# A change to a kernel

A Trainium2 kernel in raw Bass. Each change is traced through the code before it is run; then its result is given, and at the end why.

## The inputs

From the reference program:

~~~python
kernel_name = 'mk_vit_tower_cls_d2_tok_img512_r4_6244b1'
~~~

The reference program's inputs, by name, type and shape:

~~~text
x: float32 [32, 3, 64, 64]
cls_tok: float32 [1, 1, 128]
L0_tok_W: float32 [128, 768]
L0_tok_b: float32 [128]
L0_attn_wq: complex64 [8, 16, 16]
L0_attn_wk: complex64 [8, 16, 16]
L0_attn_wv: complex64 [8, 16, 16]
L0_attn_w1: complex64 [128, 128]
L0_attn_w2: complex64 [128, 128]
L0_attn_gn_scale: float32 [128]
L0_attn_gn_bias: float32 [128]
L0_ffn_gate_w: float32 [8, 128]
L0_ffn_gate_b: float32 [8]
L0_ffn_sw1: float32 [2, 512, 128]
L0_ffn_sb1: float32 [2, 512]
L0_ffn_sw2: float32 [2, 128, 512]
L0_ffn_sb2: float32 [2, 128]
L0_ffn_rw1: float32 [8, 512, 128]
L0_ffn_rb1: float32 [8, 512]
L0_ffn_rw2: float32 [8, 128, 512]
L0_ffn_rb2: float32 [8, 128]
L1_attn_w_qkv: float32 [128, 1536]
L1_attn_b_qkv: float32 [1536]
L1_attn_th1: float32 [8, 8]
L1_attn_th2: float32 [8, 8]
L1_attn_w_out: float32 [512, 128]
L1_attn_b_out: float32 [128]
L1_ffn_Wg: float32 [128, 32]
L1_ffn_W1: float32 [32, 128, 128]
L1_ffn_b1: float32 [32, 128]
L1_ffn_W2: float32 [32, 128, 128]
L1_ffn_b2: float32 [32, 128]
~~~

## The kernel

This version passes the check below. Parts that the changes do not touch are left out, as marked.

~~~python
from contextlib import ExitStack
import numpy as np
import concourse.bass as bass
from concourse import mybir
F32 = mybir.dt.float32
I32 = mybir.dt.int32
U32 = mybir.dt.uint32
F32R = mybir.dt.float32r
BF16 = mybir.dt.bfloat16
ALU = mybir.AluOpType
ACT = mybir.ActivationFunctionType
AX = mybir.AxisListType
B, S, D = 32, 17, 128
T = B * S
IMGS = 7
GT = IMGS * S
G = -(-T // GT)
KC = 6
H, E16 = 8, 16
EA, FF, FC = 10, 512, 4
NS = 2
ER = EA - NS
BS = 128
NB = (2 * T + ER * (BS - 1)) // BS
QUADS = NB // 4
ROOMS = 44 * BS
RING = 3
WRING = 7
WIDE = FF + FC + FC * D
SHARED_BANKS = (6, 7, 2, 3, 6)
DH = 64
HALF = T // 2
HC = 4
EM = 32
CAP = int(np.ceil(1.25 * 2 * T / EM))
SLOTS = CAP + CAP % 2
CHUNK = 8
QS = EM // CHUNK
CW = CHUNK * SLOTS
ROOM = 64
PAIR = 2 * ROOM
FAR = 64
TURN_BANK = (5, 0, 5, 0)
FILL_BANK = (7, None, 0, 2)
VG_BANKS = (5, 6, 7, 5, 6)
RSQRT_SEED = 0x5F3759DF
V_BANKS = (4, 7, 3, 6)
EPS = 1e-5
def rows(g):
    return min(GT, T - g * GT)
def cols(g):
    return slice(g * GT, g * GT + rows(g))
def build(nc, dram, out):
    with ExitStack() as ctx:
        def sb(name, shape, dt=F32):
            return ctx.enter_context(nc.sbuf_tensor(name, shape, dt))
        def sb_in(scope, name, shape, dt=F32):
            return scope.enter_context(nc.sbuf_tensor(name, shape, dt))
        def sem(name):
            return ctx.enter_context(nc.semaphore(name))
        ps = ctx.enter_context(nc.psum_tensor("ps", [128, 8, 512], F32))
        ident = sb("ident", [128, 128])
        gate_w = sb("gate_w", [128, ER])
        gate_b = sb("gate_b", [1, ER])
        iota = sb("iota", [GT, EM])
        route_c = sb("route_c", [GT, 5 + ER * ER + ER + NB])
        room_base = sb("room_base", [1, ER], BF16)
        zeros = sb("zeros", [128, 4 * D])
        ones_row = sb("ones_row", [NS, 128])
        b1_cols = sb("b1_cols", [128, NS * FC])
        b2_all = sb("b2_all", [128, ER, D])
        sb2_rows = sb("sb2_rows", [NS, D])
        one = sb("one", [128, 1])
        filler = sb("filler", [128, 512], BF16)
        minus_half = sb("minus_half", [GT, 1])
        ln_var = sb("ln_var", [GT, G])
        w_qkv = sb("w_qkv", [128, 3 * H * DH])
        b_qk = sb("b_qk", [128, 8])
        b_v = sb("b_v", [GT, H * DH])
        th1 = sb("th1", [GT, H * H])
        th2 = sb("th2", [HC * S, 2, H])
        sel_m = sb("sel_m", [GT, S])
        w_out = sb("w_out", [128, 4, D])
        b_out = sb("b_out", [GT, D])
        block = sb("block", [GT, GT])
        block_scaled = sb("block_scaled", [GT, GT])
        router_w = sb("router_w", [128, EM])
        before = sb("before", [GT, GT], BF16)
        ones = sb("ones", [GT, GT], BF16)
        slot_row = sb("slot_row", [GT, SLOTS])
        slot_col = sb("slot_col", [PAIR, 1])
        pair_sel = sb("pair_sel", [EM, EM // 2, PAIR], BF16)
        own_row = sb("own_row", [2 * CHUNK, CHUNK])
        ones_r = sb("ones_r", [2 * CHUNK, 128], F32R)
        moe_b1 = sb("moe_b1", [128, EM])
# ... lines 96 to 204 left out
        small = ["patch_w", "embed_ind", "embed_rows", "ident", "w_proj", "w_vg", "w_ret_out",
                 "gn_scale", "gn_bias", "sign", "decay", "centre_w", "gate_w", "gate_b", "iota", "b1_cols", "b2_all", "sb2_rows", "route_c", "room_base",
                 "w_qkv", "b_qk", "b_v", "th1", "th2", "sel_m", "w_out", "b_out", "block",
                 "block_scaled", "router_w", "before", "ones", "moe_b1", "moe_b2",
                 "slot_row", "slot_col", "pair_sel", "own_row", "m1", "m2"]
        together = (("gate_w", "gate_b", "iota", "route_c", "b1_cols", "sb2_rows"),
                    ("w_qkv", "w_out", "th1", "th2", "sel_m", "b_qk", "b_v", "b_out", "block", "block_scaled",
                     "router_w", "moe_b1", "moe_b2", "slot_row", "slot_col", "own_row"),
# ... lines 213 to 226 left out
        dve_step = sem("dve_step")
# ... lines 228 to 267 left out
        room_done = sem("room_done")
        room_ready = sem("room_ready")
        counts_done = sem("counts_done")
        tables_ready = sem("tables_ready")
        row_ready = sem("row_ready")
        scattered = sem("scattered")
# ... lines 274 to 280 left out
        o_stored = sem("o_stored")
        shared_done = sem("shared_done")
        o_loaded = [sem(f"o_loaded{g}") for g in range(G)]
        shared_added = sem("shared_added")
        first_added = sem("first_added")
        top_shifted = sem("top_shifted")
# ... lines 287 to 335 left out
        rooms = nc.dram_tensor("rooms", (ROOMS, D), F32).ap()
        o_rows = nc.dram_tensor("o_rows", (NB * BS, D), F32).ap()
# ... lines 338 to 341 left out
        blk = ctx.enter_context(nc.Block())
        def here(eng, *names):
            for n in names:
                eng.wait_ge(loaded[n], landed[n])
        def halves(ap):
            return ap.rearrange("p (a n) -> p a n", a=2)
        @blk.sync
        def _(sp):
            def load(name, dst, src):
                sp.dma_start(dst, src).then_inc(loaded[name], 16)
# ... lines 352 to 360 left out
            for name, tile in (("gate_w", gate_w), ("gate_b", gate_b), ("iota", iota), ("route_c", route_c),
                               ("b1_cols", b1_cols), ("sb2_rows", sb2_rows)):
                load(name, tile[:], dram[name])
            sp.dma_start(w1_s[:], dram["w1_s"]).then_inc(shared_loaded, 16)
# ... lines 365 to 385 left out
            def weights_of(b):
                if b >= WRING:
                    sp.wait_ge(block_down, b - WRING + 1)
                own = sp.value_load(block_of[0:1, b:b + 1], min_val=0, max_val=ER - 1)
                sp.dma_start(w_ring[:, b % WRING, :], dram["w_routed"][:, bass.ds(own, 1), :].rearrange(
                    "p a f -> p (a f)")).then_inc(w_landed[b % WRING], 16)
            def tokens_of(q):
                for b in range(4 * q, 4 * q + 4):
                    at = sp.value_load(room_at[0:1, b:b + 1], min_val=0, max_val=ROOMS - BS)
                    sp.dma_start(xb[:, b, :], rooms[bass.ds(at, BS), :]).then_inc(xb_loaded[q], 16)
            sp.wait_ge(tables_ready, 2)
            for b in range(3):
                weights_of(b)
# ... lines 399 to 415 left out
        def _(pool):
            def load(name, dst, src):
                pool.dma_start(dst, src).then_inc(loaded[name], 16)
# ... lines 419 to 436 left out
            def rstd(nth, groups=range(G)):
                for g in groups:
                    pool.wait_ge(var_ready, nth * G + g + 1)
                    nc.gpsimd.tensor_tensor(ln_rstd[:, g:g + 1], ln_var[:, g:g + 1], minus_half[:],
                                            ALU.pow).then_inc(rstd_ready, 1)
# ... lines 442 to 447 left out
            def gates(g):
                n = rows(g)
                pool.wait_ge(tanh_ready, g + 1)
                swish = vg[0:n, g, 2 * D:3 * D]
                nc.gpsimd.tensor_tensor(gate[0:n, g, :], gate_t[0:n, g, :], swish, ALU.mult).then_inc(gate_step, 1)
                pool.wait_ge(gate_step, 2 * g + 1)
                nc.gpsimd.tensor_tensor(gate[0:n, g, :], gate[0:n, g, :], swish, ALU.add).then_inc(gate_step, 1)
                pool.wait_ge(gate_step, 2 * g + 2)
                nc.gpsimd.tensor_tensor(gate_s[0:n, g, :], gate[0:n, g, :], gn_scale[0:n, :],
                                        ALU.mult).then_inc(gates_ready, 1)
                nc.gpsimd.tensor_tensor(gate_o[0:n, g, :], gate[0:n, g, :], gn_bias[0:n, :],
                                        ALU.mult).then_inc(gates_ready, 1)
            def head_rstd(g):
                n = rows(g)
                pool.wait_ge(gvar_ready, g + 1)
                own = slice(g * H, (g + 1) * H)
                nc.gpsimd.tensor_tensor(gn_rstd[0:n, own], gn_var[0:n, own], minus_half[0:n].to_broadcast([n, H]),
                                        ALU.pow).then_inc(grstd_ready, 1)
            def scatter(g):
                n = rows(g)
                pool.wait_ge(room_ready, g + 1)
                for k in range(2):
                    nc.gpsimd.indirect_dma_start(
                        rooms[:], bass.IndirectOffsetOnAxis(ap=room[0:n, g, k:k + 1], axis=0),
                        xn[0:n, g, :], None).then_inc(scattered, 16)
            def fetch(g):
                n = rows(g)
                for k in range(2):
                    nc.gpsimd.indirect_dma_start(
                        o_tok[0:n, g, k, :], None, o_rows[:],
                        bass.IndirectOffsetOnAxis(ap=row_of[0:n, g, k:k + 1], axis=0)).then_inc(o_loaded[g], 16)
            here(pool, "gn_scale", "gn_bias")
            nc.gpsimd.tensor_scalar(gn_scale[:], gn_scale[:], 0.5, None, ALU.mult).then_inc(gn_halved, 1)
            nc.gpsimd.tensor_scalar(gn_bias[:], gn_bias[:], 0.5, None, ALU.mult).then_inc(gn_halved, 1)
# ... lines 482 to 497 left out
            for g in range(1, G):
                scatter(g)
            here(pool, "th1", "th2", "sel_m")
            nc.gpsimd.tensor_tensor(mix_w[:].rearrange("p h g m -> p (h g) m"),
                                    th1[:].unsqueeze(2).to_broadcast([GT, H * H, S]),
# ... lines 503 to 520 left out
        def _(act):
            def turn_out(layer, groups=range(G)):
                for g in groups:
                    act.wait_ge(xn_turned, layer * G + g + 1)
                    nc.scalar.copy(xT[:, cols(g)], ps[:, TURN_BANK[layer] + g % 2, 0:rows(g)]).then_inc(xT_ready, 1)
            turn_out(0)
            here(act, "sign")
            for u in (0, 2, 4):
                act.wait_ge(proj_done, u + 1)
# ... lines 530 to 537 left out
            def values_out0(g):
                n = rows(g)
                act.wait_ge(vg_done, g + 1)
                nc.scalar.copy(vg[0:n, g, :], ps[0:n, VG_BANKS[g], 0:3 * D]).then_inc(vg_out, 1)
                nc.scalar.activation(gate_t[0:n, g, :], ps[0:n, VG_BANKS[g], 2 * D:3 * D], ACT.Tanh,
                                     scale=0.5).then_inc(tanh_ready, 1)
            def heads_out(g):
                if g >= 2:
                    act.wait_ge(yc_done, g - 1)
                act.wait_ge(y_done, g + 1)
                nc.scalar.copy(yT_raw[:, g % 2, :, 0:rows(g)],
                               ps[:, 4, 0:2 * GT].rearrange("p (j n) -> p j n", j=2)[:, :, 0:rows(g)]
                               ).then_inc(yT_out, 1)
            def squares(g):
                n = rows(g)
                act.wait_ge(yc_done, g + 1)
                nc.scalar.activation(sq[0:n, g % 2, :, 0:E16], ps[0:n, 5, 0:D].rearrange("p (h e) -> p h e", h=H), ACT.Square,
                                     scale=E16 ** -0.5).then_inc(sq_ready, 1)
            def z_out(g):
                act.wait_ge(z_turned, g + 1)
                nc.scalar.copy(zT[:, cols(g)], ps[:, 6, 0:rows(g)]).then_inc(zT_ready, 1)
# ... lines 559 to 561 left out
            for i in range(1, G + 6):
# ... lines 563 to 570 left out
                if 0 <= i - 6 < G:
                    turn_out(1, range(i - 6, i - 5))
            here(act, "b1_cols")
            for e in range(NS):
                for c in range(FC):
# ... lines 576 to 587 left out
            turn_out(2)
            here(act, "b_qk")
            for u in range(8):
                act.wait_ge(qk_done, u + 1)
# ... lines 592 to 626 left out
            def gathered(q):
                act.wait_ge(gather_done, q + 1)
                nc.scalar.copy(buf[:, q % 2, 0:CW], ps[:, 0, 0:CW]).then_inc(buf_ready, 1)
            gathered(0)
            for g in range(G):
                act.wait_ge(w_turned, G + g + 1)
                nc.scalar.copy(weightT[0:EM, cols(g)], ps[0:EM, 3 + g % 4, 0:rows(g)]).then_inc(wT_ready, 1)
            here(act, "moe_b1")
            for q in range(QS):
                act.wait_ge(mup_done, q + 1)
# ... lines 637 to 651 left out
        def _(dve):
            steps = [0]
            def step(ins):
                steps[0] += 1
                ins.then_inc(dve_step, 1)
                dve.wait_ge(dve_step, steps[0])
            def stats(nth, g):
                dve.wait_ge(h_joined, nth * G + g + 1)
                nc.vector.bn_stats(bn[:, g, :], h[:, g, :]).then_inc(stats_ready, 1)
            def aggregate(nth, g):
                dve.wait_ge(stats_ready, nth * G + g + 1)
                nc.vector.bn_aggr(mv[:, g, :], bn[:, g, :]).then_inc(aggr_ready, 1)
            def variance(nth, g):
                dve.wait_ge(aggr_ready, nth * G + g + 1)
                nc.vector.tensor_scalar(ln_var[:, g:g + 1], mv[:, g, 1:2], EPS, None,
                                        ALU.add).then_inc(var_ready, 1)
            def normalise(nth, g):
                dve.wait_ge(rstd_ready, nth * G + g + 1)
                nc.vector.tensor_scalar(xn[:, g, :], h[:, g, :], mv[:, g, 0:1], ln_rstd[:, g:g + 1],
                                        ALU.subtract, ALU.mult).then_inc(xn_ready, 1)
            def layernorm(nth, join):
                for t in range(G + 4):
                    if t < G:
                        join(t).then_inc(h_joined, 1)
                    for late, piece in ((1, stats), (2, aggregate), (3, variance), (4, normalise)):
                        if 0 <= t - late < G:
                            piece(nth, t - late)
            def top2(n_experts, nth):
# ... lines 680 to 684 left out
                dve.wait_ge(exp_ready, nth)
                step(nc.vector.tensor_reduce(r_sum[:], p, AX.X, ALU.add))
                step(nc.vector.reciprocal(r_sum[:], r_sum[:]))
                step(nc.vector.tensor_tensor(p, p, r_sum[:].unsqueeze(2).to_broadcast(shape), ALU.mult))
# ... lines 689 to 700 left out
                ins = nc.vector.tensor_tensor(picked[:, :, 0:n_experts], picked[:, :, 0:n_experts],
                                              second[:, :, 0:n_experts], ALU.add)
                if nth == 1:
                    ins.then_inc(picked_ready, 1)
# ... lines 705 to 709 left out
            def embedded(g):
                dve.wait_ge(embed_done, g + 1)
                return nc.vector.tensor_copy(h[0:rows(g), g, :], ps[0:rows(g), g, 0:D])
            layernorm(0, embedded)
            here(dve, "decay", "sign")
            for u in (1, 3, 5):
                dve.wait_ge(proj_done, u + 1)
# ... lines 717 to 724 left out
            def decayed(g):
                n = rows(g)
                if g >= 2:
                    dve.wait_ge(y_done, g - 1)
                for r in range(4):
                    dve.wait_ge(s_done, 4 * g + r + 1)
                    src = ps[0:n, r, 0:4 * GT].rearrange("p (j a n) -> p j a n", j=2, a=2)[:, :, :, 0:n]
                    nc.vector.tensor_tensor(sd[0:n, g % 2, r, :, :, 0:n], src,
                                            decay[0:n, r, :, 0:n].unsqueeze(2).to_broadcast([n, 2, 2, n]),
                                            ALU.mult).then_inc(s_out, 1)
            def heads(ap):
                return ap.rearrange("p (h e) -> p h e", h=H)
            def head_var(g):
                n = rows(g)
                dve.wait_ge(sq_ready, g + 1)
                nc.vector.tensor_reduce(gn_var[0:n, g * H:(g + 1) * H], sq[0:n, g % 2], AX.X,
                                        ALU.add).then_inc(gvar_ready, 1)
            def gate_heads(g):
                n = rows(g)
                dve.wait_ge(gates_ready, 2 * g + 2)
                nc.vector.tensor_tensor(z[0:n, g, :], ps[0:n, 5, 0:D], gate_s[0:n, g, :],
                                        ALU.mult).then_inc(yc_gated, 1)
            def scale_heads(g):
                n = rows(g)
                dve.wait_ge(yc_gated, g + 1)
                dve.wait_ge(grstd_ready, g + 1)
                nc.vector.tensor_tensor(heads(z[0:n, g, :]), heads(z[0:n, g, :]),
                                        gn_rstd[0:n, g * H:(g + 1) * H].unsqueeze(2).to_broadcast([n, H, E16]),
                                        ALU.mult).then_inc(z_scaled, 1)
            def offset_heads(g):
                n = rows(g)
                dve.wait_ge(z_scaled, g + 1)
                nc.vector.tensor_tensor(z[0:n, g, :], z[0:n, g, :], gate_o[0:n, g, :], ALU.add).then_inc(z_ready, 1)
            def retained(g):
                n = rows(g)
                dve.wait_ge(ret_done, g + 1)
                nc.vector.tensor_tensor(h[0:n, g, :], ps[0:n, 7, 0:D], h[0:n, g, :], ALU.add).then_inc(h_joined, 1)
            def pick(g):
                n = rows(g)
                dve.wait_ge(logits_done, g + 1)
                own = ps[0:n, 2 + g % 2, 0:ER]
                step(nc.vector.max(top8[0:n, g, :], own))
                step(nc.vector.max_index(top_i[0:n, g, :], top8[0:n, g, :], own))
                step(nc.vector.tensor_copy(top_f[0:n, g, 0:2], top_i[0:n, g, 0:2]))
                nc.vector.tensor_tensor(first2[0:n, g], iota[0:n, 0:ER].unsqueeze(1).to_broadcast([n, 2, ER]),
                                        top_f[0:n, g, 0:2].unsqueeze(2).to_broadcast([n, 2, ER]),
                                        ALU.is_equal).then_inc(first2_ready, 1)
            def place(g):
                n = rows(g)
                dve.wait_ge(room_done, g + 1)
                step(nc.vector.tensor_tensor(room_of[0:n], first2[0:n, g],
                                             ps[0:n, 4, 0:ER].unsqueeze(1).to_broadcast(
                                                 [n, 2, ER]), ALU.mult))
                with nc.allow_low_precision(reason="whole numbers below 2**24"):
                    nc.vector.tensor_reduce(room[0:n, g, :], room_of[0:n], AX.X, ALU.add).then_inc(room_ready, 1)
            for i in range(G + 8):
                if i < G:
                    decayed(i)
                if 0 <= i - 3 < G:
                    scale_heads(i - 3)
                if 0 <= i - 2 < G:
                    head_var(i - 2)
                if 0 <= i - 3 < G:
                    offset_heads(i - 3)
                if 0 <= i - 2 < G:
                    gate_heads(i - 2)
                if 0 <= i - 5 < G:
                    normalise(1, i - 5)
                if 0 <= i - 4 < G:
                    retained(i - 4)
                if 0 <= i - 4 < G:
                    stats(1, i - 4)
                    aggregate(1, i - 4)
                    variance(1, i - 4)
                if i == 6:
                    here(dve, "iota")
                if 0 <= i - 6 < G:
                    pick(i - 6)
                if 0 <= i - 7 < G:
                    place(i - 7)
            here(dve, "route_c")
            dve.wait_ge(counts_done, 1)
            step(nc.vector.tensor_tensor(over[:], ps[0:GT, 5, 0:ER].unsqueeze(2).to_broadcast([GT, ER, 5]),
                                         thresholds.unsqueeze(1).to_broadcast([GT, ER, 5]), ALU.is_gt))
            step(nc.vector.tensor_reduce(n_blocks[:], over[:], AX.X, ALU.add))
            step(nc.vector.tensor_tensor(n_before[:], below, n_blocks[:].unsqueeze(1).to_broadcast([GT, ER, ER]), ALU.mult))
            step(nc.vector.tensor_reduce(start_at[:], n_before[:], AX.X, ALU.add))
            nc.vector.tensor_scalar(room_step[:], n_blocks[0:1, 0:ER - 1], -float(BS), float(T), ALU.mult, ALU.add)
            step(nc.vector.tensor_tensor(past[:], start_at[0:1, 1:].unsqueeze(1).to_broadcast([1, NB, ER - 1]),
                                         iota[0:1, 0:NB].unsqueeze(2).to_broadcast([1, NB, ER - 1]), ALU.is_le))
            step(nc.vector.tensor_tensor(past_room[:], past[:], room_step[:].unsqueeze(1).to_broadcast([1, NB, ER - 1]),
                                         ALU.mult))
            step(nc.vector.tensor_reduce(room_sum[:], past_room[:], AX.X, ALU.add))
            with nc.allow_low_precision(reason="whole numbers below 2**24"):
                nc.vector.tensor_reduce(block_of[:], past[:], AX.X, ALU.add).then_inc(tables_ready, 1)
            nc.vector.tensor_tensor(room_at[:], room_sum[:], block_step[0:1], ALU.add).then_inc(tables_ready, 1)
            step(nc.vector.scalar_tensor_tensor(move[:], start_at[:], float(BS), minus_room, ALU.mult, ALU.add))
            step(nc.vector.tensor_tensor(moved[:], first2[:].rearrange("p g k e -> p (g k) e"),
                                         move[:].unsqueeze(1).to_broadcast([GT, 2 * G, ER]), ALU.mult))
            step(nc.vector.tensor_reduce(moved_sum[:], moved[:], AX.X, ALU.add))
            nc.vector.tensor_tensor(row_of[:].rearrange("p g k -> p (g k)"), moved_sum[:],
                                    room[:].rearrange("p g k -> p (g k)"), ALU.add).then_inc(row_ready, 1)
            nc.vector.tensor_tensor(top_e[:], top8[:], top8[:, :, 0:1].to_broadcast([GT, G, 8]),
                                    ALU.subtract).then_inc(top_shifted, 1)
            def turned_out(q):
                dve.wait_ge(xb_turned, q + 1)
                nc.vector.tensor_copy(xbT[:, 4 * q:4 * q + 4, :].rearrange("p b s -> p (b s)"),
                                      ps[:, 2 + q % 2, :]).then_inc(xbT_ready, 1)
            def block_biased(b):
                own = dve.value_load(block_of[0:1, b:b + 1], min_val=0, max_val=ER - 1)
                dve.wait_ge(block_down, b + 1)
                nc.vector.tensor_tensor(o_sb[:, b, :], ps[:, 4 + b % 2, 0:D],
                                        b2_all[:, bass.ds(own, 1), :].rearrange("p a d -> p (a d)"),
                                        ALU.add).then_inc(block_out, 1)
            dve.wait_ge(tables_ready, 1)
            here(dve, "b2_all")
            turned_out(0)
            turned_out(1)
            turned_out(2)
            block_biased(0)
            turned_out(3)
            for b in range(1, NB):
                block_biased(b)
            for g in range(G):
                n = rows(g)
                dve.wait_ge(shared_done, g + 1)
                nc.vector.tensor_tensor(h[0:n, g, :], ps[0:n, SHARED_BANKS[g], 0:D], h[0:n, g, :],
                                        ALU.add).then_inc(shared_added, 1)
            dve.wait_ge(top_exp, 1)
            step(nc.vector.tensor_reduce(e_sum[:], top_e[:], AX.X, ALU.add))
            step(nc.vector.reciprocal(e_sum[:], e_sum[:]))
            step(nc.vector.tensor_tensor(pair_w[:], top_e[:, :, 0:2], e_sum[:].unsqueeze(2).to_broadcast([GT, G, 2]),
                                         ALU.mult))
            def experts_joined(g):
                n = rows(g)
                dve.wait_ge(o_loaded[g], 32)
                dve.wait_ge(shared_added, g + 1)
                nc.vector.scalar_tensor_tensor(h[0:n, g, :], o_tok[0:n, g, 0, :], pair_w[0:n, g, 0:1], h[0:n, g, :],
                                               ALU.mult, ALU.add).then_inc(first_added, 1)
                dve.wait_ge(first_added, g + 1)
                return nc.vector.scalar_tensor_tensor(h[0:n, g, :], o_tok[0:n, g, 1, :], pair_w[0:n, g, 1:2],
                                                      h[0:n, g, :], ALU.mult, ALU.add)
            layernorm(2, experts_joined)
            here(dve, "b_out", "b_v", "block", "block_scaled")
            dve.wait_ge(xn_ready, 3 * G)
            step(nc.vector.tensor_tensor(h[:], h[:], b_out[:].unsqueeze(1).to_broadcast([GT, G, D]), ALU.add))
            def values_out(g):
                n = rows(g)
                dve.wait_ge(v_done, g + 1)
                nc.vector.tensor_tensor(v1[0:n, g, :], ps[0:n, V_BANKS[g % 4], :], b_v[0:n, :],
                                        ALU.add).then_inc(v_out, 1)
            def mask_dots(g):
                n = rows(g)
                if g >= 2:
                    dve.wait_ge(mix_done, g - 1)
                for p in range(2):
                    dve.wait_ge(dots_done, 2 * g + p + 1)
                    src = ps[0:n, p, 0:4 * GT].rearrange("p (c n) -> p c n", c=4)[:, :, 0:n]
                    nc.vector.tensor_tensor(dots_m[0:n, g % 2, p, :, 0:n], src,
                                            block_scaled[0:n, 0:n].unsqueeze(1).to_broadcast([n, 4, n]),
                                            ALU.mult).then_inc(dots_out, 1)
            mask_dots(0)
            values_out(0)
            values_out(1)
            mask_dots(1)
            values_out(2)
            for i in range(G + 3):
                if i >= 4:
                    aggregate(3, i - 4)
                    variance(3, i - 4)
                if i < G:
                    n = rows(i)
                    dve.wait_ge(mix_done, i + 1)
                    mixed = ps[0:n, 2, 0:H * S].rearrange("p (h m) -> p h m", h=H)
                    step(nc.vector.tensor_reduce(sm_max[0:n, i % 2], mixed, AX.X, ALU.max))
                    nc.vector.tensor_tensor(sm_e[0:n, i % 2], mixed,
                                            sm_max[0:n, i % 2].unsqueeze(2).to_broadcast([n, H, S]),
                                            ALU.subtract).then_inc(mix_read, 1)
                if i < G:
                    dve.wait_ge(sme_ready, i + 1)
                    step(nc.vector.tensor_reduce(sm_sum[0:n, i % 2], sm_e[0:n, i % 2], AX.X, ALU.add))
                    step(nc.vector.reciprocal(sm_sum[0:n, i % 2], sm_sum[0:n, i % 2]))
                    nc.vector.tensor_tensor(sm_p[0:n, i % 2], sm_e[0:n, i % 2],
                                            sm_sum[0:n, i % 2].unsqueeze(2).to_broadcast([n, H, S]),
                                            ALU.mult).then_inc(smp_ready, 1)
                if i >= 4:
                    normalise(3, i - 4)
                if i == 0:
                    values_out(3)
                    values_out(4)
                if i >= 3:
                    g = i - 3
                    m = rows(g)
                    dve.wait_ge(proj1_done, g + 1)
                    nc.vector.tensor_tensor(h[0:m, g, :], ps[0:m, 6, 0:D], h[0:m, g, :],
                                            ALU.add).then_inc(h_joined, 1)
                    stats(3, g)
                if 2 <= i + 1 < G:
# ... lines 923 to 944 left out
            top2(EM, 1)
            step(nc.vector.tensor_tensor(r_sum[:], top8[:, :, 0], top8[:, :, 1], ALU.add))
            step(nc.vector.tensor_scalar(r_sum[:], r_sum[:], 1e-9, None, ALU.max))
            step(nc.vector.reciprocal(r_sum[:], r_sum[:]))
# ... lines 949 to 964 left out
            nc.vector.tensor_tensor(weight[:], second[:], probs[:], ALU.mult).then_inc(weight_ready, 1)
            here(dve, "slot_row", "slot_col", "own_row")
            def onehots(q, g):
                if q >= QS:
                    return
                m = rows(g)
                if q >= 2:
                    dve.wait_ge(wrow_done, q - 1)
                nc.vector.tensor_tensor(
                    disp[0:m, q % 2, g].rearrange("p (e c) -> p e c", e=CHUNK),
                    slots[0:m, g, q * CHUNK:(q + 1) * CHUNK].unsqueeze(2).to_broadcast([m, CHUNK, SLOTS]),
                    slot_row[0:m].unsqueeze(1).to_broadcast([m, CHUNK, SLOTS]),
                    ALU.is_equal).then_inc(onehot_ready, 1)
# ... lines 978 to 985 left out
            def slot_weights(q):
                dve.wait_ge(wrow_done, q + 1)
                if q >= 2:
                    dve.wait_ge(wcast_done, q - 1)
                nc.vector.tensor_tensor(
                    wrow[:, q % 2].rearrange("p (e c) -> p e c", e=CHUNK),
                    ps[0:2 * CHUNK, 2, 0:CW].rearrange("p (e c) -> p e c", e=CHUNK),
                    own_row[:].unsqueeze(2).to_broadcast([2 * CHUNK, CHUNK, SLOTS]),
                    ALU.mult).then_inc(wrow_ready, 1)
            def backs(q, units):
                for u in range(8 * q + units[0], 8 * q + units[1]):
                    dve.wait_ge(spread_done, u + 1)
                    if q >= 2:
                        dve.wait_ge(combined, q - 1)
                    nc.vector.tensor_scalar(halves(back[:, (u // 2) % 8, :])[:, u % 2],
                                            ps[0:PAIR, 4 + u % 2, 0:HALF],
                                            slot_col[:, 0:1], None, ALU.is_equal).then_inc(back_ready, 1)
            def low_out(q):
                dve.wait_ge(mout_hi, q + 1)
                nc.vector.tensor_tensor(o_lo[:, q], ps[0:PAIR, 3, :], o_hi[:, q].bitcast(F32),
                                        ALU.subtract).then_inc(mout_lo, 1)
# ... lines 1007 to 1012 left out
            for q in range(QS):
# ... lines 1014 to 1038 left out
                if q == QS - 2:
                    step(nc.vector.tensor_reduce(r_max[:], weight[:], AX.X, ALU.add))
                    nc.vector.tensor_scalar(fallback[:], r_max[:], 1e-12, None, ALU.is_le)
                    step(nc.vector.tensor_scalar(kept[:], r_max[:], 1e-12, None, ALU.is_gt))
                    for g in range(G):
                        last = nc.vector.scalar_tensor_tensor(h[:, g, :], xn[:, g, :], fallback[:, g:g + 1],
                                                              h[:, g, :], ALU.mult, ALU.add)
                    step(last)
            low_out(QS - 1)
            for g in range(G):
                n = rows(g)
                dve.wait_ge(y_turned, g + 1)
                nc.vector.scalar_tensor_tensor(ymoe[0:n, g, :], ps[0:n, g, 0:D], kept[0:n, g:g + 1],
                                               h[0:n, g, :], ALU.mult, ALU.add).then_inc(result_ready, 1)
        @blk.tensor
        def _(pe):
            def mm(out_, lhsT, rhs, first=True, last=True):
                return nc.tensor.matmul(out_, lhsT, rhs, start=first, stop=last)
# ... lines 1057 to 1069 left out
            def turn_tokens(layer, groups=range(G), between=None):
                turn(xn_ready, [layer * G + g + 1 for g in range(G)], xn, xn_turned, (xT_ready, layer * G),
                     bank=TURN_BANK[layer], banks=2, groups=groups, between=between, fill_bank=FILL_BANK[layer])
            def fill(count, bank):
                for _ in range(count):
                    mm(ps[:, bank, :], filler[:, 0:128], filler[:])
            pe.wait_ge(filler_ready, 1)
            fill(6, 7)
            here(pe, "patch_w")
            for c in range(KC - 1):
                pe.wait_ge(patches_loaded[c], 16)
                for g in range(G):
                    mm(ps[0:rows(g), g, 0:D], patchesT[:, c, cols(g)], patch_w[:, c, :], c == 0, False)
            here(pe, "embed_ind", "embed_rows")
            pe.wait_ge(patches_loaded[KC - 1], 16)
            for g in range(G):
                n = rows(g)
                mm(ps[0:n, g, 0:D], patchesT[:, KC - 1, cols(g)], patch_w[:, KC - 1, :], False, False)
                mm(ps[0:n, g, 0:D], embed_ind[:, 0:n], embed_rows[:], False, True).then_inc(embed_done, 1)
            here(pe, "ident")
            fill(4, 7)
            turn_tokens(0)
            here(pe, "w_proj")
            pe.wait_ge(xT_ready, G)
            for u in range(6):
# ... lines 1095 to 1098 left out
                last.then_inc(proj_done, 1)
            here(pe, "w_vg")
            def values_gates(g):
                if g >= 3:
                    pe.wait_ge(tanh_ready, g - 2)
                mm(ps[0:rows(g), VG_BANKS[g], 0:3 * D], xT[:, cols(g)], w_vg[:]).then_inc(vg_done, 1)
            def scores(g):
                n = rows(g)
                for r in range(4):
                    own = slice(32 * r, 32 * r + 32)
                    if g >= 1:
                        pe.wait_ge(s_out, 4 * (g - 1) + r + 1)
                    for j in range(2):
                        dst = ps[0:n, r, 0:4 * GT].rearrange("p (j a n) -> p j a n", j=2, a=2)[:, j, :, 0:n]
                        last = mm(dst, kT[own, j, cols(g)], qT0[own, j, :, cols(g)])
                    last.then_inc(s_done, 1)
# ... lines 1115 to 1127 left out
            def centre(g):
                n = rows(g)
                pe.wait_ge(yT_out, g + 1)
                if g == 0:
                    here(pe, "centre_w")
                    pe.wait_ge(tanh_ready, 4)
                else:
                    pe.wait_ge(yc_gated, g)
                for j in range(2):
                    last = mm(ps[0:n, 5, j * (D // 2):(j + 1) * (D // 2)], yT_raw[:, g % 2, j, 0:n], centre_w[:])
                last.then_inc(yc_done, 1)
            def turn_z(g):
                n = rows(g)
                pe.wait_ge(z_ready, g + 1)
                if g == 0:
                    pe.wait_ge(tanh_ready, G)
                else:
                    pe.wait_ge(zT_ready, g)
                nc.tensor.transpose(ps[0:D, 6, 0:n], z[0:n, g, :], ident[0:n, 0:n]).then_inc(z_turned, 1)
            def retention_out(g):
                n = rows(g)
                pe.wait_ge(zT_ready, g + 1)
                if g == 0:
                    here(pe, "w_ret_out")
                else:
                    pe.wait_ge(h_joined, G + g)
                mm(ps[0:n, 7, 0:D], zT[:, cols(g)], w_ret_out[:]).then_inc(ret_done, 1)
            def logits(layer, g, bank, w):
                n_e = w.shape[1]
                pe.wait_ge(xT_ready, layer * G + g + 1)
                mm(ps[0:rows(g), bank, g * n_e:(g + 1) * n_e], xT[:, cols(g)], w[:]).then_inc(logits_done, 1)
            def first_logits(g):
                if g >= 2:
                    pe.wait_ge(first2_ready, g - 1)
                dst = ps[0:rows(g), 2 + g % 2, 0:ER]
                mm(dst, ones_row[0:1, 0:rows(g)], gate_b[:], True, False)
                pe.wait_ge(xT_ready, G + g + 1)
                mm(dst, xT[:, cols(g)], gate_w[:], False, True).then_inc(logits_done, 1)
# ... lines 1166 to 1178 left out
            def counts():
                for f in range(G):
                    n = rows(f)
                    for k in range(2):
                        last = mm(ps[0:GT, 5, 0:ER], ones[0:n, :], first2[0:n, f, k, :],
                                  f == 0 and k == 0, f == G - 1 and k == 1)
                last.then_inc(counts_done, 1)
# ... lines 1186 to 1191 left out
            for i in range(1, G + 7):
# ... lines 1193 to 1202 left out
                if 0 <= i - 4 < G:
                    retention_out(i - 4)
                if i == 6:
                    here(pe, "gate_w", "gate_b", "before", "ones", "room_base")
                    pe.wait_ge(zeroed, 1)
                    pe.wait_ge(s_out, 4 * G)
                if 0 <= i - 6 < G:
                    turn_tokens(1, range(i - 6, i - 5))
                if 0 <= i - 7 < G:
                    first_logits(i - 7)
                if 0 <= i - 8 < G - 1:
                    rooms_of(i - 8)
            def shared_up(e, c):
                if e or c >= 2:
                    pe.wait_ge(hid_ready, e * FC + (c - 1))
                for a in range(2):
                    last = mm(ps[:, 2 * (c % 2) + a, 0:HALF], w1_s[:, e, c * 128:(c + 1) * 128],
                              xT[:, a * HALF:(a + 1) * HALF])
                last.then_inc(up_done, 1)
            def shared_down(g):
                n = rows(g)
                dst = ps[0:n, SHARED_BANKS[g], 0:D]
                if g == G - 1:
                    pe.wait_ge(shared_added, 1)
                mm(dst, ones_row[:, 0:n], sb2_rows[:], True, False)
                for e in range(NS):
                    for c in range(FC):
                        last = mm(dst, hid_s[:, e, c, cols(g)], w2_s[:, e, c, :], False,
                                  e == NS - 1 and c == FC - 1)
                last.then_inc(shared_done, 1)
            def turn_blocks(q):
                pe.wait_ge(xb_loaded[q], 64)
                if q >= 2:
                    pe.wait_ge(xbT_ready, q - 1)
                for b in range(4):
                    last = nc.tensor.transpose(ps[:, 2 + q % 2, b * BS:(b + 1) * BS], xb[:, 4 * q + b, :], ident[:])
                last.then_inc(xb_turned, 1)
            def block_ups(b):
                pe.wait_ge(xbT_ready, b // 4 + 1)
                pe.wait_ge(w_landed[b % WRING], 16 * (b // WRING + 1))
                if b >= 2:
                    pe.wait_ge(block_hid, FC * (b - 1))
                for c in range(FC):
                    last = mm(ps[:, b % 2, c * BS:(c + 1) * BS],
                              w_ring[:, b % WRING, c * 128:(c + 1) * 128],
                              xbT[:, b, :])
                last.then_inc(block_up, 1)
            def block_downs(b):
                pe.wait_ge(block_hid, FC * (b + 1))
                if b >= 2:
                    pe.wait_ge(block_out, b - 1)
                for c in range(FC):
                    last = mm(ps[:, 4 + b % 2, 0:D], hid_b[:, b % RING, c, :],
                              w_ring[:, b % WRING, FF + FC + c * D:FF + FC + (c + 1) * D], c == 0, c == FC - 1)
                last.then_inc(block_down, 1)
            pe.wait_ge(xT_ready, 2 * G)
            pe.wait_ge(shared_loaded, 32)
            shared_up(0, 0)
            rooms_of(G - 1)
            counts()
            for c in range(1, FC):
                shared_up(0, c)
            for c in range(FC):
                shared_up(1, c)
            pe.wait_ge(hid_ready, NS * FC)
            pe.wait_ge(tables_ready, 1)
            turn_blocks(0)
            turn_blocks(1)
            block_ups(0)
            for b in range(NB):
                if b + 1 < NB:
                    block_ups(b + 1)
                if b < 2:
                    turn_blocks(2 + b)
                block_downs(b)
            here(pe, "sb2_rows")
            for g in range(G):
                shared_down(g)
            fill(10, 0)
            turn_tokens(2)
            here(pe, "w_qkv", "w_out")
            pe.wait_ge(xT_ready, 3 * G)
            for u in range(8):
                if u >= 2:
                    pe.wait_ge(qk_out, u - 1)
                for a in range(2):
                    last = mm(ps[:, 2 * (u % 2) + a, 0:HALF], w_qkv[:, u * 128:(u + 1) * 128],
                              xT[:, a * HALF:(a + 1) * HALF])
                last.then_inc(qk_done, 1)
            def values(g):
                if g >= len(V_BANKS):
                    pe.wait_ge(v_out, g - len(V_BANKS) + 1)
                mm(ps[0:rows(g), V_BANKS[g % 4], :], xT[:, cols(g)], w_qkv[:, 2 * H * DH:]).then_inc(v_done, 1)
            pe.wait_ge(qk_out, 8)
            pe.wait_ge(mixw_ready, 2)
            def dots(g):
                n = rows(g)
                if g >= 1:
                    pe.wait_ge(dots_out, 2 * g)
                for c in range(4):
                    for p in range(2):
                        last = mm(ps[0:n, p, c * GT:c * GT + n], k1T[64 * p:64 * p + 64, c, cols(g)],
                                  qT[64 * p:64 * p + 64, c, cols(g)])
                        if c == 3:
                            last.then_inc(dots_done, 1)
            def mix(g):
                n = rows(g)
                pe.wait_ge(dots_out, 2 * g + 2)
                if g >= 1:
                    pe.wait_ge(mix_read, g)
                for hh in range(H):
                    last = mm(ps[0:n, 2, 0:H * S], dots_m[0:n, g % 2, hh % 2, hh // 2, 0:n],
                              mix_w[0:n, hh].rearrange("p g m -> p (g m)"), hh == 0, hh == H - 1)
                last.then_inc(mix_done, 1)
            def turn_probs(g):
                n = rows(g)
                pe.wait_ge(smp_ready, g + 1)
                if g >= 1:
                    pe.wait_ge(attn_ready, 2 * g)
                flat = sm_p[0:n, g % 2].rearrange("p h m -> p (h m)")
                for c in range(2):
                    last = nc.tensor.transpose(ps[0:HC * S, 5, c * 128:c * 128 + n],
                                               flat[:, c * HC * S:(c + 1) * HC * S], ident[0:n, 0:n])
                last.then_inc(p_turned, 1)
            def mix2(g):
                n = rows(g)
                pe.wait_ge(pT_ready, g + 1)
                for c in range(2):
                    last = mm(ps[0:n, 5, 0:H * S], pT[:, g % 2, c, 0:n],
                              mix2_w[:, c].rearrange("p h m -> p (h m)"), c == 0, c == 1)
                last.then_inc(mix2_done, 1)
            def turn_attn(g):
                n = rows(g)
                for p in range(2):
                    pe.wait_ge(attn_ready, 2 * g + p + 1)
                    if g >= 1:
                        pe.wait_ge(attnT_ready, 2 * g + p - 1)
                    elif p == 0:
                        pe.wait_ge(v_out, G)
                    for i in range(4):
                        last = nc.tensor.transpose(ps[0:n, 4 + 3 * p, i * GT:i * GT + n],
                                                   attn[0:n, g % 2, 4 * p + i, 0:n], ident[0:n, 0:n])
                    last.then_inc(attn_turned, 1)
            def attend(g):
                n = rows(g)
                pe.wait_ge(attnT_ready, 2 * g + 2)
                if g >= 1:
                    pe.wait_ge(ao_ready, g)
                for hh in range(H):
                    last = mm(ps[64 * (hh % 2):64 * (hh % 2) + 64, 3, (hh // 2) * GT:(hh // 2) * GT + n],
                              v1[0:n, g, hh * DH:(hh + 1) * DH], attnT[0:n, g % 2, hh // 4, hh % 4, 0:n])
                last.then_inc(pv_done, 1)
            def project(g):
                n = rows(g)
                pe.wait_ge(ao_ready, g + 1)
                if g >= 1:
                    pe.wait_ge(h_joined, 3 * G + g)
                for c in range(4):
                    last = mm(ps[0:n, 6, 0:D], aoT[:, g % 2, c, 0:n], w_out[:, c, :], c == 0, c == 3)
                last.then_inc(proj1_done, 1)
# ... lines 1363 to 1367 left out
            for i in range(G + 3):
# ... lines 1369 to 1375 left out
                if i == G + 2:
                    here(pe, "router_w")
                    turn_tokens(3, range(3))
                if i >= 3:
# ... lines 1380 to 1391 left out
            logits(3, G - 1, 7, router_w)
            here(pe, "before", "ones", "moe_b2")
            fill(22, 2)
            pe.wait_ge(picked_ready, 1)
# ... lines 1396 to 1401 left out
            turn(slots_ready, [1] * G, slots, w_turned, (wT_ready, 0), bank=3, banks=4)
            here(pe, "m1", "m2", "pair_sel")
            pe.wait_ge(x_split, 2)
            def gather(q, part):
# ... lines 1406 to 1417 left out
            def weight_rows(q):
                if q >= 1:
                    pe.wait_ge(mhid_ready, q)
                for g in range(G):
                    n = rows(g)
                    last = mm(ps[0:2 * CHUNK, 2, 0:CW], w_hl[0:n, g * QS + q, :], disp[0:n, q % 2, g, :],
                              g == 0, g == G - 1)
                last.then_inc(wrow_done, 1)
            def moe_up(q, part):
                if part == 0:
                    pe.wait_ge(buf_ready, q + 1)
                    pe.wait_ge(gaps_zero, 1)
                    if q >= 1:
                        pe.wait_ge(relu_ready, 2 * q)
                for e in range(4 * part, 4 * part + 4):
                    last = mm(ps[:, 1, e * SLOTS:(e + 3) * SLOTS], m1[:, q * CHUNK + e, :],
                              buf[:, q % 2, e * SLOTS:(e + 3) * SLOTS])
                if part == 1:
                    last.then_inc(mup_done, 1)
            def weight_cast(q):
                pe.wait_ge(wrow_ready, q + 1)
                mm(ps[:, 2, 0:CW], ones_r[:], wrow[:, q % 2, :]).then_inc(wcast_done, 1)
            def moe_down(q, part):
                if part == 0:
                    pe.wait_ge(mhid_ready, q + 1)
                    if q >= 1:
                        pe.wait_ge(mout_lo, q)
                for p in (2 * part, 2 * part + 1):
                    for half in range(2):
                        last = mm(ps[ROOM * half:ROOM * (half + 1), 3, p * D:(p + 1) * D],
                                  mhid[:, q, 2 * p + half, :], m2[:, q * CHUNK + 2 * p + half, :])
                if part == 1:
                    last.then_inc(mdown_done, 1)
            def spread(u):
                if u >= 2:
                    pe.wait_ge(back_ready, u - 1)
                mm(ps[0:PAIR, 4 + u % 2, 0:HALF], pair_sel[:, u // 2, :],
                   slotT[:, (u % 2) * HALF:(u % 2 + 1) * HALF]).then_inc(spread_done, 1)
# ... lines 1456 to 1509 left out
def lay_out(i):
# ... lines 1511 to 1521 left out
    def parts(w):
        return w.view(f).reshape(*w.shape, 2)
# ... lines 1524 to 1562 left out
    a["b2_all"] = i["L0_ffn_rb2"].reshape(ER * D)
    a["sb2_rows"] = i["L0_ffn_sb2"]
    a["w_qkv"] = i["L1_attn_w_qkv"]
    a["b_qk"] = i["L1_attn_b_qkv"][:2 * H * DH].reshape(8, 128).T
# ... lines 1567 to 1581 left out
    a["slot_col"] = np.tile(room, 2)[:, None]
    a["pair_sel"] = ((np.arange(EM)[:, None, None] == 2 * np.arange(EM // 2)[:, None] + np.arange(PAIR) // ROOM) &
                     (np.arange(PAIR) % ROOM < SLOTS)).astype(f)
    a["own_row"] = np.tile(np.eye(CHUNK, dtype=f), (2, 1))
# ... lines 1586 to 1590 left out
def kernel(**inputs):
    import concourse.bacc as bacc
    from concourse.bass_utils import run_bass_kernel_spmd
    arrays = lay_out({k: np.ascontiguousarray(v) for k, v in inputs.items()})
    nc = bacc.Bacc("TRN2", target_bir_lowering=False, num_devices=1)
    dram = {k: nc.dram_tensor("in_" + k, v.shape, mybir.dt.from_np(v.dtype), kind="ExternalInput").ap()
            for k, v in arrays.items()}
    out = nc.dram_tensor("out_h", (T, D), F32, kind="ExternalOutput").ap()
    build(nc, dram, out)
    r = run_bass_kernel_spmd(nc, [{"in_" + k: v for k, v in arrays.items()}], core_ids=[0])
    return r.results[0]["out_h"].reshape(B, S, D)
~~~

## The check

Each version is built for the chip and then run in the instruction-level simulator with its race detector on. The run must end, and the outputs must be finite and agree with the reference within bounds. A version can fail by a data race, a semaphore race, a deadlock, NaN or inf, wrong values, a read of memory that it has not written, or a refusal by the build. The simulator fills memory that was never written with NaN and refuses most reads of bytes that still belong to an earlier tile.

## Change 1, to the kernel above

~~~diff
--- before.py
+++ after.py
@@ -27,7 +27,7 @@
 RING = 3
 WRING = 7
 WIDE = FF + FC + FC * D
-SHARED_BANKS = (6, 7, 2, 3, 6)
+SHARED_BANKS = (6, 7, 4, 5, 6)
 DH = 64
 HALF = T // 2
 HC = 4
@@ -836,6 +836,11 @@
                 nc.vector.tensor_tensor(o_sb[:, b, :], ps[:, 4 + b % 2, 0:D],
                                         b2_all[:, bass.ds(own, 1), :].rearrange("p a d -> p (a d)"),
                                         ALU.add).then_inc(block_out, 1)
+            for g in range(G):
+                n = rows(g)
+                dve.wait_ge(shared_done, g + 1)
+                nc.vector.tensor_tensor(h[0:n, g, :], ps[0:n, SHARED_BANKS[g], 0:D], h[0:n, g, :],
+                                        ALU.add).then_inc(shared_added, 1)
             dve.wait_ge(tables_ready, 1)
             here(dve, "b2_all")
             turned_out(0)
@@ -845,11 +850,6 @@
             turned_out(3)
             for b in range(1, NB):
                 block_biased(b)
-            for g in range(G):
-                n = rows(g)
-                dve.wait_ge(shared_done, g + 1)
-                nc.vector.tensor_tensor(h[0:n, g, :], ps[0:n, SHARED_BANKS[g], 0:D], h[0:n, g, :],
-                                        ALU.add).then_inc(shared_added, 1)
             dve.wait_ge(top_exp, 1)
             step(nc.vector.tensor_reduce(e_sum[:], top_e[:], AX.X, ALU.add))
             step(nc.vector.reciprocal(e_sum[:], e_sum[:]))
@@ -1265,19 +1265,19 @@
             for c in range(FC):
                 shared_up(1, c)
             pe.wait_ge(hid_ready, NS * FC)
-            pe.wait_ge(tables_ready, 1)
+            here(pe, "sb2_rows")
+            for g in range(G):
+                shared_down(g)
             turn_blocks(0)
             turn_blocks(1)
             block_ups(0)
+            pe.wait_ge(shared_added, G)
             for b in range(NB):
                 if b + 1 < NB:
                     block_ups(b + 1)
                 if b < 2:
                     turn_blocks(2 + b)
                 block_downs(b)
-            here(pe, "sb2_rows")
-            for g in range(G):
-                shared_down(g)
             fill(10, 0)
             turn_tokens(2)
             here(pe, "w_qkv", "w_out")
~~~

### Trace

1. The hunks, in order.
   - `SHARED_BANKS` goes from (6, 7, 2, 3, 6) to (6, 7, 4, 5, 6), so groups 2 and 3 of the shared output move to PSUM banks 4 and 5.
   - On vector, the five shared adds (wait `shared_done`, increment `shared_added`, touch `h`) are put before `turned_out(0)`.
   - Their old place after the `block_biased` loop is emptied.
   - On tensor, `pe.wait_ge(tables_ready, 1)` goes. `here(pe, "sb2_rows")` and five `shared_down` calls enter before `turn_blocks(0)`. `pe.wait_ge(shared_added, G)` is put before the block loop, and the old calls after it go.

2. Sizes: T = 32*17 = 544, GT = 119, G = 5, rows(4) = 68, ER = 8, NB = 2104 // 128 = 16, NS*FC = 8. No shape changes; each shared output is 128 fp32, 512 bytes of a 2 KiB bank.

3. Does the new order deadlock? Tensor reaches `shared_down(0)` to `(3)` with `hid_ready` at 8, and `shared_down(4)` needs `shared_added` 1. Vector gives that after `shared_done` 1, with nothing from the blocks in front of it. Vector then needs `shared_done` 5, which tensor gives before `turn_blocks(0)`. The later wait for `shared_added` 5 needs no block work either. The order is free of a cycle in the printed lines.

4. Are the operands there? `w2_s` falls under `pe.wait_ge(shared_loaded, 32)` as printed, `hid_s` under `hid_ready` 8, and `sb2_rows` under its `here`, now ahead of its first read. `ones_row` was already read by `first_logits`. Written-bits are also sound: each group opens with `first=True` in its own bank, and bank 6 is reopened only after `shared_added` 1.

5. Banks 6 and 7. Bank 6 last held `turn_z(4)`, read by `z_out(4)`; `retention_out(4)` waited for `zT_ready` 5. Bank 7 last held `ret_done` data, read by `retained(4)`. `pe.wait_ge(xT_ready, 2 * G)` follows layer-1 normalise of group 4, which follows that read through `h_joined` and the statistics. Both banks are free.

6. Bank 5, group 3. `counts()` writes `ps[0:GT, 5, 0:ER]` and increments `counts_done`. Vector then reads it: `step(nc.vector.tensor_tensor(over[:], ps[0:GT, 5, 0:ER]...`. What holds `shared_down(3)`, writing `ps[0:119, 5, 0:128]`, until that read is done? After `counts()` tensor waits only in `shared_up` and at `hid_ready` 8, then at `sb2_rows`. The printed vector code never increments `hid_ready`; it comes from the scalar engine's shared loop, whose body (576 to 587) is left out. Tensor's own printed path has no wait on a vector result made after `counts_done`.

7. In the old order `pe.wait_ge(tables_ready, 1)` stood here. `tables_ready` is raised by the `block_of` reduction, after the stepped `over`, so it covered this read. The new wait `shared_added, G` stands after the shared matmuls, and the `shared_added` 1 wait stands at g = 4, after g = 2 and 3. Neither closes bank 5. `xb_loaded` depends on `tables_ready` through sync, but `turn_blocks(0)` now follows the shared group.

8. Bank 4, group 2. `place(4)` waits for `room_done` 5 and reads `ps[0:n, 4, 0:ER]`. `rooms_of(G - 1)` fills it just before `counts()`; its body is left out, but its result precedes the read, so no wait inside it can cover the read. No later printed tensor wait names `room_ready`. `shared_down(2)` writes partitions 0 to 118 of the same bank, so this read is open too.

9. The PSUM page of the Trainium skill states that two engines on one bank and quadrant at once collide, disjoint columns included. Here even columns 0 to 7 coincide. Seven more `shared_up` units take time, but duration is no order, and independent engines are ordered only by semaphores.

10. Remaining places. Bank 2 for `turn_blocks(0)` was last read for hidden values, covered by `hid_ready` 8. Banks 4 and 5 for `block_downs` are covered by `shared_added` 5. `experts_joined` still waits for `shared_added`. `turn_tokens(2)` in banks 5 and 6 follows normalised rows, hence all block reads. These hold.

11. Weighing: the write of `shared_down(3)` into bank 5 against vector's `over` read, and that of `shared_down(2)` into bank 4 against the read in `place(4)`, have no ordering in the printed code. A hidden scalar wait on vector progress is the only way they could be closed. Wrong values would need an unlucky schedule, while a race detector needs only the missing order. The forecast is a data race on PSUM.

Verdict before the run: it fails with a data race (chance of passing: 7 in 100).

### Result

The version failed with a data race.

~~~text
PsumBankConflict: PSUM bank conflict (core 0): PE WRITE(ps) and the earlier DVE READ(ps) both use PSUM bank 4, partitions 0-31, and nothing orders them: the earlier instruction is DVE instruction #123 and engine PE is only synchronized with DVE instructions through #122.
Prior Instruction I-1405 : DVE TensorTensor wait:S[room_done]>=5 out=[dt.float32@room_of_set:[[16, 68], [1, 16]]] in=[dt.bfloat16@first2_set+64:[[80, 68], [1, 16]], dt.float32@ps_set+2048:[[4096, 68], [0, 2], [1, 8]]] op=AluOpType.mult  update:S[dve_step]++1
Current Instruction I-2627 :  PE Matmult out=[dt.float32@ps_set+2048:[[4096, 119], [1, 128]]] in=[dt.float32@sb2_rows_set:[[128, 2], [1, 128]], dt.float32@ones_row_set:[[128, 2], [1, 119]]] start_tensor_calc=True stop_tensor_calc=False tile_size=(32, 128) tile_position=(0, 0) 
~~~

## Trying a fix

Step 8 found it: DVE #123, I-1405, is the `room_of` multiply of `place(4)`; PE I-2627 opens `shared_down(2)` in bank 4. Steps 6 and 7 name bank 5's twin and the deleted `tables_ready` wait, which must return before `shared_down`; it closes both.

~~~diff
--- before.py
+++ after.py
@@ -1266,4 +1266,5 @@
                 shared_up(1, c)
             pe.wait_ge(hid_ready, NS * FC)
+            pe.wait_ge(tables_ready, 1)
             here(pe, "sb2_rows")
             for g in range(G):
~~~

The first `tables_ready` increment follows the stepped `room_of` multiply and the stepped `over` comparison, so both reads precede the shared matmuls. Vector raises it before its first `shared_done` wait, so no cycle arises from the printed lines. `shared_added` 5 still guards `block_downs`. The remaining risk is an ordering in left-out scalar or sync lines that the moved shared group disturbs and the first message hid; it looks small. Chance of passing: 90 in 100.

The patched version passed the check.

The run confirms that one `tables_ready` wait clears the reported pair; the patched version was not run on a chip. The patch cures the fault, since both reads now precede the shared matmuls. It gives up any overlap of groups 0 and 1, in banks 6 and 7, with the table work, though only groups 2 and 3 need the wait.

## Why change 1 failed

The rule that decides is that two engines must not be in one PSUM bank and quadrant at once; it stands in the PSUM page of the Trainium skill. Before the change, `tables_ready` came ahead of all block work and the shared outputs used banks 6, 7, 2 and 3. By that page a chip raises `PSUM_COLLISION` if the accesses overlap; unordered, the write can also replace room numbers before they are read. That timing was not run.

The trace in hindsight. The forecast was right. Step 8 decided it, and step 7 gave the missing wait; both hold. Steps 6 and 8 left open what the unprinted scalar shared loop waits for; the message settles that it does not order bank 4. The bank-5 read of `over` against `shared_down(3)` is likely a second open pair, which the message does not name.

To carry over. When a block of matmuls is moved ahead of a semaphore wait or given new PSUM banks, find the last read or write by every other engine in each bank and quadrant that it writes, and check that a wait before the first matmul there covers it, directly or through another engine.
